# A change to a kernel

A Trainium2 kernel in raw Bass. Each change is traced through the code before it is run; then its result is given, and at the end why.

## The inputs

From the reference program:

~~~python
kernel_name = 'mk_xattn_ffn_d1_seqx_r8_75fbd6'
~~~

The reference program's inputs, by name, type and shape:

~~~text
x: float32 [2, 512, 128]
ctx_1024: float32 [2, 154, 128]
L0_xattn_ln_m_g: float32 [128]
L0_xattn_ln_m_b: float32 [128]
L0_xattn_ln_l_g: float32 [128]
L0_xattn_ln_l_b: float32 [128]
L0_xattn_Wq: float32 [128, 1024]
L0_xattn_Wkv: float32 [128, 2048]
L0_xattn_Wout: float32 [1024, 128]
L0_ffn_Wg: float32 [128, 8]
L0_ffn_W1: float32 [8, 128, 256]
L0_ffn_b1: float32 [8, 256]
L0_ffn_W2: float32 [8, 256, 128]
L0_ffn_b2: float32 [8, 128]
~~~

## The kernel

This version passes the check below. Parts that the changes do not touch are left out, as marked.

~~~python
from contextlib import ExitStack
import concourse.bass as bass
from concourse import mybir
F32 = mybir.dt.float32
F32R = mybir.dt.float32r
ALU = mybir.AluOpType
ACT = mybir.ActivationFunctionType
AX = mybir.AxisListType
P = 128
B, N, D = 2, 512, 128
M = 154
H, HD = 16, 64
PAIRS = H // 2
STEPS = PAIRS * B
J = N + M
# ... lines 16 to 21 stand in the diff
HC = HID // P
EPS = 1e-5
SCALE = HD ** -0.5
GROUPS = KT // 2
UNITS = 6
TURN = 32
RING = 8
# ... lines 29 to 47 stand in the diff
            return stack.enter_context(nc.sbuf_tensor(name, shape, dt))
        def ps(name, shape):
            return stack.enter_context(nc.psum_tensor(name, shape, F32))
        def sem(name):
            return stack.enter_context(nc.semaphore(name))
        x_tok = sb("x_tok", [P, B, QT, D])
        acc = x_tok
        ctx_tok = sb("ctx_tok", [CP, B, CT, D])
        rows = sb("rows", [E * HC + 4, P])
        cols = sb("cols", [P, E * HC + 4])
        ident = sb("ident", [P, P])
# ... lines 59 to 62 left out
        earlier = sb("earlier", [P, E, E])
        half_power = sb("half_power", [P, QT + CT])
        stats = sb("stats", [P, B, QT + CT, 6])
        moments = sb("moments", [P, B, QT + CT, 2])
        var_eps = sb("var_eps", [P, B, QT + CT])
        rstd = sb("rstd", [P, B, QT + CT])
        normed = sb("normed", [P, B, QT + CT, D])
        kv_t = sb("kv_t", [P, B, J])
        kv_hi = sb("kv_hi", [P, B, J], F32R)
# ... lines 72 to 74 left out
        wqk_lo = sb("wqk_lo", [P, 2, 2, P], F32R)
        wv_raw = sb("wv_raw", [P, 2 * P])
        wv_hi = sb("wv_hi", [P, 2, 2 * P], F32R)
# ... lines 78 to 84 stand in the diff
        probs = sb("probs", [P, RING, 2, N])
        psum_acc = sb("psum_acc", [P, 2, 2, N])
        recips = sb("recips", [P, 2, N])
        o_t = sb("o_t", [P, B, PAIRS, N])
        wout_sb = sb("wout_sb", [P, PAIRS, D])
# ... lines 90 to 110 left out
        sc = ps("sc", [P, 2, 2, N])
        mx = ps("mx", [P, 2, N])
        pj = ps("pj", [P, N])
        o_ps = ps("o_ps", [P, N])
        first_k = [sc[:, 0, half, :] for half in range(2)]
        x1_ps = [mx[:, 0, :], o_ps[:, :]]
# ... lines 117 to 129 left out
        cols_ready = sem("cols_ready")
# ... lines 131 to 133 left out
        rstd_ready = sem("rstd_ready")
        normed_ready = sem("normed_ready")
        normed1_ready = sem("normed1_ready")
        norm_turned = sem("norm_turned")
        kv_ready = sem("kv_ready")
        kv_hi_ready = sem("kv_hi_ready")
        kv_lo_ready = sem("kv_lo_ready")
        wqk_hi_ready = sem("wqk_hi_ready")
        wqk_split = sem("wqk_split")
        wqk0_hi_ready = sem("wqk0_hi_ready")
        wqk0_split = sem("wqk0_split")
        wv0_hi_ready = sem("wv0_hi_ready")
        wv0_split = sem("wv0_split")
        wv_hi_ready = sem("wv_hi_ready")
        wv_split = sem("wv_split")
        q_ready = sem("q_ready")
        k_ready = sem("k_ready")
        v_ready = sem("v_ready")
        q_hi_done = sem("q_hi_done")
        q_lo_done = sem("q_lo_done")
        k_hi_done = sem("k_hi_done")
        k_lo_done = sem("k_lo_done")
        v_copied = sem("v_copied")
        mx_ready = sem("mx_ready")
        max_done = sem("max_done")
        neg_ready = sem("neg_ready")
        neg_turned = sem("neg_turned")
        row_done = sem("row_done")
# ... lines 162 to 167 left out
        sum_copied = sem("sum_copied")
        recip_done = sem("recip_done")
        o_norm = sem("o_norm")
        out_proj = sem("out_proj")
        x1_ready = sem("x1_ready")
# ... lines 173 to 176 left out
        x2_hi = sem("x2_hi")
        x2_lo = sem("x2_lo")
        logits_ready = sem("logits_ready")
        gate_sub = sem("gate_sub")
        gate_exp = sem("gate_exp")
        score_ready = sem("score_ready")
        score_turned = sem("score_turned")
        score_copied = sem("score_copied")
# ... lines 185 to 188 left out
        y_ready = sem("y_ready")
        acc_v = sem("acc_v")
        stored = sem("stored")
        block = stack.enter_context(nc.Block())
        wq_pair = wq.rearrange("d (r c) -> d r c", c=P)
# ... lines 194 to 202 stand in the diff
                sp.dma_start(x_tok[:, b], x[b].rearrange("(t p) d -> p t d", p=P)).then_inc(x_in[b], 16)
                if b == 0:
                    sp.dma_start(ctx_tok[:, :, :, :].rearrange("p b t d -> p (b t) d"),
                                 ctx_in.rearrange("b (t p) d -> p (b t) d", p=CP)).then_inc(ctx_loaded, 16)
            sp.dma_start(rows[0:E * HC, :], b1.rearrange("e (c p) -> (e c) p", p=P)).then_inc(rows_loaded, 16)
# ... lines 208 to 228 left out
            sp.dma_start(w2_sb[:, :, :], w2.rearrange("e (c p) d -> p (e c) d", p=P)).then_inc(tail_loaded, 16)
            sp.dma_start(wg_sb[:, :], wg).then_inc(tail_loaded, 16)
            sp.dma_start(b2_sb[:, :], b2).then_inc(tail_loaded, 16)
            for e in range(2):
                load_w1(e)
# ... lines 234 to 247 stand in the diff
                pe.matmul(out_ap, st_hi, mv_hi, start=True, stop=False)
                pe.matmul(out_ap, st_hi, mv_lo, start=False, stop=False)
                return pe.matmul(out_ap, st_lo, mv_hi, start=False, stop=True)
            def project_q(n, bank=pj):
                b, w = batch_of(n), pair_of(n) % 2
                three(bank[:, :], wqk_hi[:, w, 0, :], wqk_lo[:, w, 0, :], kv_hi[:, b, 0:N], kv_lo[:, b, 0:N]) \
                    .then_inc(q_ready, 1)
            def project_k(n, half, bank=pj):
# ... lines 256 to 270 stand in the diff
                pe.wait_ge(k_hi_done, 2 * n + (1 if u < QT else 2))
                tiles = [u] if u < QT else [2 * (u - QT), 2 * (u - QT) + 1]
# ... lines 273 to 285 stand in the diff
                    pe.wait_ge(q_lo_done, s + 1)
                    pe.wait_ge(k_lo_done, 2 * (s + 1))
                e = s * KT + kt
                if e >= 2:
                    pe.wait_ge(exp_done, e - 1)
                at = slice(kt * KP, (kt + 1) * KP)
                for k_part, q_part in ((0, 0), (0, 1), (1, 0)):
                    for h in range(2):
                        r = slice(h * HD, (h + 1) * HD)
                        pe.matmul(sc[0:KP, kt % 2, h, :], k_pair[r, s % QKB, k_part, at],
                                  q_pair[r, s % QKB, q_part, :], start=(k_part + q_part == 0), stop=False)
            def shift(s, g):
                if g == 0:
                    pe.wait_ge(row_done, s + 1)
                for n in range(4):
                    r = slice(n * TURN, (n + 1) * TURN)
                    mm = pe.matmul(sc[0:KP, n // 2, n % 2, :], ones_r[r, :], max_row[r, s % 2, :],
# ... lines 303 to 319 stand in the diff
                pe.wait_ge(added, (KT - 1) * (s + 1))
                for h in range(2):
                    mm = pe.matmul(bank[h * HD:(h + 1) * HD, :], ones[0:KP, :], psum_acc[0:KP, s % 2, h, :],
                                   start=True, stop=True)
                mm.then_inc(sum_ready, 1)
            pe.wait_ge(consts, 1)
            pe.wait_ge(rows_loaded, 16 * 5)
# ... lines 327 to 335 stand in the diff
                        at = slice((n - QT) * CP, (n - QT + 1) * CP)
                        mm = pe.transpose(bank[:, 1, at], normed[0:CP, b, n, :], ident[0:CP, 0:CP])
                    if n in (QT - 1, QT + CT - 1):
                        mm.then_inc(norm_turned, 1)
            turn_inputs(0, mx)
            pe.wait_ge(kv_lo_ready, 1)
            pe.wait_ge(wqk0_split, 1)
            project_q(0)
            project_k(0, 0, first_k[0])
# ... lines 345 to 417 stand in the diff
                        pe.wait_ge(v_copied, v_count(*v_thirds(s, 0)))
# ... lines 419 to 424 stand in the diff
                pv(s, 1)
# ... lines 426 to 437 stand in the diff
                if made:
                    lead(s + 2, 1)
                shift(s, 2)
                if made:
                    if s >= 1:
                        pe.wait_ge(sum_copied, s)
                    else:
                        pe.wait_ge(k_lo_done, 2 * (s + 2) + 1)
# ... lines 446 to 467 stand in the diff
                    pe.wait_ge(sum_copied, STEPS - 1)
                for t in range(QT):
                    mm = pe.transpose(pj[:, t * P:(t + 1) * P], normed[:, b, t, :], ident[:, :])
                mm.then_inc(x2_turned, 1)
# ... lines 472 to 485 stand in the diff
            def bias_term(b):
                pe.wait_ge(score_copied, b + 1)
                pe.wait_ge(x2_lo, b + 1)
                for t in range(QT):
                    mm = pe.matmul(pj[:, t * P:(t + 1) * P], score_t[:, b, t * P:(t + 1) * P],
# ... lines 491 to 505 left out
            def expert_out(g):
                e = g % E
                if g >= 2:
                    pe.wait_ge(acc_v, QT * (g - 1))
                else:
                    pe.wait_ge(gate_sub if g else x1_ready, 1)
                pe.wait_ge(relu_done, HC * (g + 1))
                for t in range(QT):
                    for c in range(HC):
# ... lines 515 to 548 stand in the diff
        def _(act):
            act.dma_start(wqk_raw[:, 0, 0], wq_pair[:, 0]).then_inc(wqk_loaded[0], 16)
            act.dma_start(wqk_raw[:, 0, 1], wkv_pair[:, 0]).then_inc(wqk_loaded[0], 16)
# ... lines 552 to 554 left out
            def q_high(n):
                act.wait_ge(q_ready, n + 1)
                act.activation(q_pair[:, n % QKB, 0, :], pj[:, :], ACT.Copy, scale=SCALE).then_inc(q_hi_done, 1)
            def k_high(n, half, bank=pj):
# ... lines 559 to 567 stand in the diff
                act.wait_ge(shifted, s * GROUPS + kt // 2 + 1)
                if e >= RING:
                    act.wait_ge(pv_done, e - RING + 1)
                    r = e - RING
                    act.wait_ge(added, (KT - 1) * (r // KT) + max(r % KT, 1))
                act.activation(probs[0:KP, e % RING, :, :], sc[0:KP, kt % 2, :, :], ACT.Exp).then_inc(exp_done, 1)
            def copy_output(s):
                act.wait_ge(pv_done, KT * (s + 1))
                act.copy(o_t[:, batch_of(s), pair_of(s), :], o_ps[:, :]).then_inc(o_copied, 1)
# ... lines 577 to 585 left out
            def inputs_high(b):
                for i, at in enumerate([slice(0, N), slice(N, J)]):
                    act.wait_ge(kv_ready, 2 * b + i + 1)
                    act.copy(kv_hi[:, b, at], kv_t[:, b, at]).then_inc(kv_hi_ready, 1)
            inputs_high(0)
            q_high(0)
            k_high(0, 0, first_k[0])
# ... lines 593 to 615 stand in the diff
                if made:
                    q_high(s + 2)
                exponent(s, 1)
                if s >= 1:
                    copy_output(s - 1)
# ... lines 621 to 625 left out
                if made:
                    k_high(s + 2, 0)
                exponent(s, 3)
                if s >= 1:
                    copy_sum(s - 1)
                exponent(s, 4)
# ... lines 632 to 645 stand in the diff
                    act.wait_ge(y_ready, (n - FR) // HC + 1)
                act.activation(relu_ring[:, n % FR, :], hid_ps[:, n % 4, :], ACT.Relu,
                               bias=cols[:, n % (E * HC):n % (E * HC) + 1]).then_inc(relu_done, 1)
            def copy_scores(b):
# ... lines 650 to 655 stand in the diff
                for c in range(HC):
# ... lines 657 to 667 stand in the diff
            own = [0]
            def chained(op):
# ... lines 670 to 679 left out
            def apply_norm(b, tiles):
                for n, tile in tiles:
                    r = tile.shape[0]
                    dve.tensor_scalar(normed[0:r, b, n, :], tile, moments[0:r, b, n, 0:1],
                                      rstd[0:r, b, n:n + 1], ALU.subtract, ALU.mult).then_inc(normed_ready, 1)
            def q_low(n):
                dve.wait_ge(q_hi_done, n + 1)
                dve.scalar_tensor_tensor(q_pair[:, n % QKB, 1, :], pj[:, :], SCALE,
                                         q_pair[:, n % QKB, 0, :].bitcast(F32),
                                         ALU.mult, ALU.subtract).then_inc(q_lo_done, 1)
            def k_low(n, half, bank=pj):
                dve.wait_ge(k_hi_done, 2 * n + half + 1)
# ... lines 692 to 708 stand in the diff
                for copy in range(2):
                    dve.tensor_reduce(neg_max[:, copy, :, 0:QT], part_max[:, :, :, :].rearrange("p a h t -> p h t a"),
                                      AX.X, ALU.min).then_inc(neg_ready, 1)
# ... lines 712 to 718 stand in the diff
                dve.wait_ge(exp_done, e + 1)
                dve.wait_ge(added, (KT - 1) * s + kt - 1)
                dve.tensor_tensor(psum_acc[0:KP, s % 2, :, :], psum_acc[0:KP, s % 2, :, :],
                                  probs[0:KP, e % RING, :, :], ALU.add).then_inc(added, 1)
            def reciprocal(s, c):
                dve.wait_ge(sum_copied, s + 1)
                at = recips[:, s % 2, c * P:(c + 1) * P]
                dve.reciprocal(at, at).then_inc(recip_done, 1)
            chained(dve.memset(moments[:, :, :, :], 1.0))
            dve.memset(neg_max[:, :, :, :], 0.0)
            def input_tiles(b):
                return [(t, x_tok[:, b, t, :]) for t in range(QT)] + \
                       [(QT + t, ctx_tok[:, b, t, :]) for t in range(CT)]
# ... lines 732 to 750 left out
            inputs_gained(0, mx)
            dve.wait_ge(wqk0_hi_ready, 1)
            dve.tensor_tensor(wqk_lo[:, 0, :, :], wqk_raw[:, 0, :, :], wqk_hi[:, 0, :, :].bitcast(F32),
                              ALU.subtract).then_inc(wqk0_split, 1)
            for i, at in enumerate([slice(0, N), slice(N, J)]):
# ... lines 756 to 808 stand in the diff
            def x1_and_moments(b, bank):
                dve.wait_ge(out_proj, b + 1)
                dve.tensor_tensor(acc[:, b].rearrange("p t d -> p (t d)"), bank,
                                  x_tok[:, b].rearrange("p t d -> p (t d)"), ALU.add).then_inc(x1_ready, 1)
                dve.wait_ge(x1_ready, b + 1)
# ... lines 814 to 816 left out
            def norm_x1(b):
                dve.wait_ge(rstd_ready, B + b + 1)
                apply_norm(b, [(t, acc[:, b, t, :]) for t in range(QT)])
# ... lines 820 to 829 left out
            def gate_end(b):
# ... lines 831 to 845 left out
                chained(dve.scalar_tensor_tensor(g_top[:, b], g_rank[:, b], float(TOPK), g_prob[:, b],
                                                 ALU.is_lt, ALU.mult))
                chained(dve.tensor_reduce(g_tsum[:, b, :], g_top[:, b], AX.X, ALU.add))
                chained(dve.reciprocal(g_trec[:, b, :], g_tsum[:, b, :]))
                dve.tensor_tensor(score[:, b], g_top[:, b],
                                  g_trec[:, b, :].unsqueeze(2).to_broadcast([P, QT, E]), ALU.mult) \
# ... lines 852 to 857 stand in the diff
            def add_expert(g):
                b, e = g // E, g % E
# ... lines 860 to 889 stand in the diff
        def _(pool):
            pool.memset(ident[:, :], 0.0).then_inc(setup_p, 1)
# ... lines 892 to 903 left out
            def split_qk(p):
# ... lines 905 to 909 left out
                pool.tensor_tensor(wqk_lo[:, p % 2, :, :], wqk_raw[:, p % 2, :, :],
                                   wqk_hi[:, p % 2, :, :].bitcast(F32), ALU.subtract).then_inc(wqk_split, 1)
            for b in range(B):
                pool.wait_ge(var_ready, 2 * (b + 1))
                pool.tensor_tensor(rstd[:, b, :], var_eps[:, b, :], half_power[:, :], ALU.pow) \
# ... lines 915 to 929 stand in the diff
                                   ALU.subtract).then_inc(kv_lo_ready, 1)
# ... lines 931 to 937 stand in the diff
                                   ALU.subtract).then_inc(wv_split, 1)
            def split_w1(e):
# ... lines 940 to 944 left out
            def gather(s, kt):
                e = s * KT + kt
                pool.wait_ge(exp_done, e + 1)
                if kt == 1:
                    if s >= 2:
                        pool.wait_ge(sum_ready, s - 1)
                    first = probs[0:KP, (e - 1) % RING, :, :]
                else:
                    pool.wait_ge(added, (KT - 1) * s + kt - 1)
                    first = psum_acc[0:KP, s % 2, :, :]
                pool.tensor_tensor(psum_acc[0:KP, s % 2, :, :], first, probs[0:KP, e % RING, :, :], ALU.add) \
                    .then_inc(added, 1)
            def normalise(s):
                pool.wait_ge(o_copied, s + 1)
                pool.wait_ge(recip_done, RC * (s + 1))
# ... lines 960 to 973 stand in the diff
                    normalise(s - 2)
# ... lines 975 to 982 stand in the diff
                    normalise(STEPS - 1)
                pool.wait_ge(var_ready, 2 * B + b + 1)
                pool.tensor_tensor(rstd[:, b, 0:QT], var_eps[:, b, 0:QT], half_power[:, 0:QT], ALU.pow) \
                    .then_inc(rstd_ready, 1)
# ... lines 987 to 1004 left out
~~~

## The check

Each version is built for the chip and then run in the instruction-level simulator with its race detector on. The run must end, and the outputs must be finite and agree with the reference within bounds. A version can fail by a data race, a semaphore race, a deadlock, NaN or inf, wrong values, a read of memory that it has not written, or a refusal by the build. The simulator fills memory that was never written with NaN and refuses most reads of bytes that still belong to an earlier tile.

## Change 1, to the kernel above

~~~diff
--- before.py
+++ after.py
@@ -16,6 +16,8 @@
 QT = N // P
 KT = 6
 KP = J // KT
+KW = 4 * KP
+KR = J - KW
 CT = 2
 CP = M // CT
 E, HID, TOPK = 8, 256, 2
@@ -29,19 +31,20 @@
 QKB = 3
 RC = 4
 FR = 6
+NORMED0 = 2 * QT + CT
 def pair_of(s):
     return 2 * (s // 4) + s % 2
 def batch_of(s):
     return s // 2 % 2
 def v_thirds(s, sub):
-    j, b = s // 4 + 1, batch_of(s)
-    if j >= PAIRS // 2 or sub == 2:
+    n = s // 2 + 1
+    if n >= STEPS // 2 or sub == 2:
         return None
     if s % 2 == 0:
-        return j, b, sub
-    return (j, b, 2) if sub == 1 else None
-def v_count(j, b, third):
-    return (j * B + b) * 3 + third + 1
+        return n, sub
+    return (n, 2) if sub == 1 else None
+def v_count(n, third):
+    return n * 3 + third + 1
 def xattn_moe(nc, x, ctx_in, g_m, b_m, g_l, b_l, wq, wkv, wout, wg, w1, b1, w2, b2, out):
     with ExitStack() as stack:
         def sb(name, shape, dt=F32):
@@ -78,7 +81,7 @@
         wv_lo = sb("wv_lo", [P, 2, 2 * P], F32R)
         q_pair = sb("q_pair", [P, QKB, 2, N], F32R)
         k_pair = sb("k_pair", [P, QKB, 2, J], F32R)
-        v_sb = sb("v_sb", [P, 2, B, KT, 2 * P])
+        v_sb = sb("v_sb", [P, 2, KT, 2 * P])
         part_max = sb("part_max", [P, 2, 2, QT])
         neg_max = sb("neg_max", [P, 2, 2, TURN])
         max_row = sb("max_row", [P, 2, N], F32R)
@@ -194,9 +197,9 @@
         wkv_pair = wkv.rearrange("d (r c) -> d r c", c=P)
         wkv_two = wkv.rearrange("d (r c) -> d r c", c=2 * P)
         def k_cols(part):
-            return slice(N, J) if part else slice(0, N)
+            return slice(KW, J) if part else slice(0, KW)
         def k_width(part):
-            return J - N if part else N
+            return KR if part else KW
         @block.sync
         def _(sp):
             for b in range(B):
@@ -234,14 +237,17 @@
             for s in range(STEPS):
                 if s % 4 < 2 and pair_of(s) + 2 < PAIRS:
                     load_qk(pair_of(s) + 2)
-                if s % 4 == 1 and s // 4 + 2 < PAIRS // 2:
+                if s % 4 == 2 and s // 4 + 2 < PAIRS // 2:
                     load_v(s // 4 + 2)
                 if s >= 4 and s - 2 < E:
                     load_w1(s - 2)
-            for b in range(B):
-                sp.wait_ge(acc_v, QT * E * (b + 1))
-                sp.dma_start(out[b].rearrange("(t p) d -> p t d", p=P), acc[:, b]).then_inc(stored, 16)
-            sp.wait_ge(stored, 16 * B)
+            sp.wait_ge(acc_v, QT * E)
+            sp.dma_start(out[0].rearrange("(t p) d -> p t d", p=P), acc[:, 0]).then_inc(stored, 16)
+            for t in range(0, QT, 2):
+                sp.wait_ge(acc_v, QT * (B * E - 1) + t + 2)
+                sp.dma_start(out[1].rearrange("(t p) d -> p t d", p=P)[:, t:t + 2], acc[:, 1, t:t + 2]) \
+                  .then_inc(stored, 16)
+            sp.wait_ge(stored, 16 * 3)
         @block.tensor
         def _(pe):
             def three(out_ap, st_hi, st_lo, mv_hi, mv_lo):
@@ -256,15 +262,16 @@
                 b, w = batch_of(n), pair_of(n) % 2
                 three(bank[:, 0:k_width(half)], wqk_hi[:, w, 1, :], wqk_lo[:, w, 1, :], kv_hi[:, b, k_cols(half)],
                       kv_lo[:, b, k_cols(half)]).then_inc(k_ready, 1)
-            def project_v(j, b, third, bank=pj):
+            def project_v(n, third, bank=pj):
+                b, w = n % B, n // B % 2
                 for i in range(2):
                     kt = third * 2 + i
                     at = slice(kt * KP, (kt + 1) * KP)
                     mm = three(bank[0:KP, i * 2 * P:(i + 1) * 2 * P], kv_hi[:, b, at], kv_lo[:, b, at],
-                               wv_hi[:, j % 2, :], wv_lo[:, j % 2, :])
+                               wv_hi[:, w, :], wv_lo[:, w, :])
                 mm.then_inc(v_ready, 1)
-            def lead(n, u):
-                if n * UNITS + u > 0:
+            def lead(n, u, banks=mx):
+                if n * UNITS + u > 0 and banks is mx:
                     pe.wait_ge(max_done, n * UNITS + u)
                 if u == 0:
                     pe.wait_ge(q_hi_done, n + 1)
@@ -273,13 +280,13 @@
                 for i, t in enumerate(tiles):
                     for h in range(2):
                         r = slice(h * HD, (h + 1) * HD)
-                        to = mx[:, h, :] if u < QT else mx[:, h, i * M:(i + 1) * M]
+                        to = banks[:, h, 0:KW] if u < QT else banks[:, h, i * KR:(i + 1) * KR]
                         mm = pe.matmul(to, q_pair[r, n % QKB, 0, t * P:(t + 1) * P],
                                        k_pair[r, n % QKB, 0, k_cols(u >= QT)], start=True, stop=True)
                 mm.then_inc(mx_ready, 1)
             def turn_max(n):
                 pe.wait_ge(neg_ready, 2 * (n + 1))
-                pe.transpose(pj[:, 0:P], neg_max[:, :, :, :].rearrange("p a h c -> p (a h c)"), ident[:, :]) \
+                pe.transpose(mx[:, 0, 0:P], neg_max[:, :, :, :].rearrange("p a h c -> p (a h c)"), ident[:, :]) \
                   .then_inc(neg_turned, 1)
             def dots(s, kt):
                 if kt == 0:
@@ -303,17 +310,16 @@
                                    start=False, stop=True)
                 mm.then_inc(shifted, 1)
             def pv(s, kt):
-                p, b = pair_of(s), batch_of(s)
-                j = p // 2
+                p = pair_of(s)
                 if kt == 0:
-                    pe.wait_ge(v_copied, v_count(j, b, 2))
+                    pe.wait_ge(v_copied, v_count(s // 2, 2))
                     if s >= 1:
                         pe.wait_ge(o_copied, s)
                 e = s * KT + kt
                 pe.wait_ge(exp_done, e + 1)
                 for h in range(2):
                     at = (p % 2) * P + h * HD
-                    mm = pe.matmul(o_ps[h * HD:(h + 1) * HD, :], v_sb[0:KP, j % 2, b, kt, at:at + HD],
+                    mm = pe.matmul(o_ps[h * HD:(h + 1) * HD, :], v_sb[0:KP, s // 2 % 2, kt, at:at + HD],
                                    probs[0:KP, e % RING, h, :], start=(kt == 0), stop=(kt == KT - 1))
                 mm.then_inc(pv_done, 1)
             def total(s, bank=pj):
@@ -327,9 +333,13 @@
             pe.transpose(o_ps[:, 0:E * HC + 4], rows[:, :], ident[0:E * HC + 4, 0:E * HC + 4]) \
               .then_inc(cols_turned, 1)
             def turn_inputs(b, bank):
-                normalised = normed1_ready if b else normed_ready
                 for n in range(QT + CT):
-                    pe.wait_ge(normalised, n + 1)
+                    if b == 0:
+                        pe.wait_ge(normed_ready, n + 1)
+                    elif n < QT:
+                        pe.wait_ge(normed_ready, QT + CT + n + 1)
+                    else:
+                        pe.wait_ge(normed1_ready, n - QT + 1)
                     if n < QT:
                         mm = pe.transpose(bank[:, 0, n * P:(n + 1) * P], normed[:, b, n, :], ident[:, :])
                     else:
@@ -345,73 +355,76 @@
             pe.wait_ge(kv_lo_ready, 2)
             project_k(0, 1, first_k[1])
             lead(0, 0)
-            turn_inputs(1, sc[:, 1])
-            pe.wait_ge(cols_ready, 1)
-            pe.wait_ge(wv0_split, 1)
-            project_v(0, 0, 0, o_ps)
-            lead(0, 1)
+            lead(0, 1, sc[:, 1])
+            pe.wait_ge(max_done, 1)
+            lead(0, 2)
             pe.wait_ge(q_lo_done, 1)
             pe.wait_ge(wqk_split, 1)
             project_q(1)
-            lead(0, 2)
-            pe.wait_ge(k_lo_done, 1)
-            project_k(1, 0, first_k[0])
-            lead(0, 3)
+            pe.wait_ge(max_done, 2)
+            lead(0, 3, sc[:, 1])
+            pe.wait_ge(cols_ready, 1)
+            pe.wait_ge(wv0_split, 1)
+            project_v(0, 0, o_ps)
             pe.wait_ge(k_lo_done, 2)
-            project_k(1, 1, first_k[1])
+            turn_inputs(1, sc[:, 0])
+            pe.wait_ge(max_done, 3)
+            lead(0, 4)
             pe.wait_ge(v_copied, 1)
-            project_v(0, 0, 1, o_ps)
-            lead(0, 4)
+            project_v(0, 1, o_ps)
+            pe.wait_ge(max_done, 4)
+            lead(0, 5, sc[:, 1])
+            pe.wait_ge(v_copied, 2)
+            project_v(0, 2, o_ps)
+            pe.wait_ge(kv_ready, 2 * B)
+            dots(0, 0)
+            pe.wait_ge(max_done, 5)
+            project_k(1, 1, mx[:, 1])
+            pe.wait_ge(v_copied, 3)
+            project_k(1, 0, o_ps)
+            turn_max(0)
+            pe.wait_ge(max_done, 6)
+            dots(0, 1)
+            shift(0, 0)
+            pe.wait_ge(k_lo_done, 4)
+            lead(1, 0)
+            pe.wait_ge(kv_lo_ready, 2 * B)
             pe.wait_ge(q_lo_done, 2)
-            project_v(0, 0, 2, pj)
-            lead(0, 5)
-            pe.wait_ge(v_copied, 2)
-            pe.wait_ge(kv_lo_ready, 2 * B)
-            project_v(0, 1, 0, o_ps)
-            pe.wait_ge(v_copied, 3)
-            turn_max(0)
-            lead(1, 0)
-            pe.wait_ge(v_copied, 4)
-            project_v(0, 1, 1, o_ps)
+            project_q(2)
             lead(1, 1)
-            pe.wait_ge(v_copied, 5)
-            project_v(0, 1, 2, o_ps)
-            pe.wait_ge(kv_ready, 2 * B)
-            pe.wait_ge(k_lo_done, 4)
-            for s in range(STEPS):
-                nxt, made = s + 1 < STEPS, s + 2 < STEPS
-                if nxt:
+            pe.wait_ge(q_lo_done, 3)
+            project_v(1, 0)
+            lead(1, 2)
+            for s in range(STEPS - 1):
+                made = s + 2 < STEPS
+                if s >= 1:
                     lead(s + 1, 2)
-                dots(s, 0)
-                dots(s, 1)
-                if nxt:
+                    dots(s, 0)
+                    dots(s, 1)
                     lead(s + 1, 3)
-                shift(s, 0)
-                if made:
-                    if s % 4 in (2, 3):
-                        pe.wait_ge(wqk_split, pair_of(s + 2))
-                    pe.wait_ge(row_done, s + 1)
-                    project_q(s + 2)
-                if s >= 1:
+                    shift(s, 0)
+                    if made:
+                        if s % 4 in (2, 3):
+                            pe.wait_ge(wqk_split, pair_of(s + 2))
+                        pe.wait_ge(k_lo_done, 2 * (s + 2))
+                        project_q(s + 2)
                     pv(s - 1, 4)
                     pv(s - 1, 5)
-                if v_thirds(s, 0):
-                    if s % 4 == 0:
-                        pe.wait_ge(wv_split, s // 4 + 1)
-                    pe.wait_ge(q_lo_done, s + 3)
-                    project_v(*v_thirds(s, 0))
-                if nxt:
-                    lead(s + 1, 4)
+                    if v_thirds(s, 0):
+                        if s % 4 == 2:
+                            pe.wait_ge(wv_split, s // 4 + 1)
+                        pe.wait_ge(q_lo_done, s + 3)
+                        project_v(*v_thirds(s, 0))
+                lead(s + 1, 4 if s >= 1 else 3)
                 dots(s, 2)
                 dots(s, 3)
-                if nxt:
-                    lead(s + 1, 5)
+                lead(s + 1, 5 if s >= 1 else 4)
                 shift(s, 1)
                 if v_thirds(s, 1):
                     if s >= 1:
                         pe.wait_ge(o_copied, s)
                     else:
-                        pe.wait_ge(v_copied, 6)
+                        pe.wait_ge(k_lo_done, 4)
                     project_v(*v_thirds(s, 1), o_ps)
                 if made:
                     if v_thirds(s, 0):
@@ -419,6 +432,10 @@
                     else:
                         pe.wait_ge(q_lo_done, s + 3)
                     project_k(s + 2, 0)
+                if s == 0:
+                    lead(1, 5)
+                if s >= 1:
+                    turn_max(s + 1)
                 if v_thirds(s, 1):
                     pe.wait_ge(v_copied, v_count(*v_thirds(s, 1)))
                 pv(s, 0)
@@ -426,12 +443,11 @@
                 if s >= 1:
                     if made:
                         pe.wait_ge(k_lo_done, 2 * (s + 2) + 1)
-                    else:
-                        pe.wait_ge(row_done, s + 1)
                     total(s - 1)
-                if s == STEPS - 1:
-                    break
+                else:
+                    turn_max(s + 1)
                 if made:
+                    pe.wait_ge(row_done, s + 2)
                     lead(s + 2, 0)
                 dots(s, 4)
                 dots(s, 5)
@@ -446,22 +462,17 @@
                     project_k(s + 2, 1)
                 pv(s, 2)
                 pv(s, 3)
-                if made:
-                    pe.wait_ge(k_lo_done, 2 * (s + 3))
-                else:
-                    pe.wait_ge(sum_copied, s)
-                turn_max(s + 1)
             def out_project(b, bank, tiles):
                 for t in tiles:
                     for r in range(PAIRS):
-                        if t == 0 and r == PAIRS - 1:
-                            pe.wait_ge(o_norm, STEPS if b else STEPS - 2)
+                        if t == 0 and r >= PAIRS - 2:
+                            pe.wait_ge(o_norm, (STEPS if b else STEPS - 2) - (PAIRS - 1 - r))
                         mm = pe.matmul(bank[:, t * P:(t + 1) * P], o_t[:, b, r, t * P:(t + 1) * P],
                                        wout_sb[:, r, :], start=(r == 0), stop=(r == PAIRS - 1))
                 if t == QT - 1:
                     mm.then_inc(out_proj, 1)
             def turn_x2(b):
-                pe.wait_ge(normed_ready, QT + CT + QT * (b + 1))
+                pe.wait_ge(normed_ready, NORMED0 + QT * (b + 1))
                 if b:
                     pe.wait_ge(acc_ready, 1)
                 else:
@@ -472,14 +483,14 @@
             def logits(b):
                 pe.wait_ge(x2_copied, b + 1)
                 if b:
-                    pe.wait_ge(x1_ready, 2)
+                    pe.wait_ge(score_copied, 1)
                 for t in range(QT):
                     mm = pe.matmul(logits_ps[b][:, t * E:(t + 1) * E], kv_t[:, b, t * P:(t + 1) * P], wg_sb[:, :],
                                    start=True, stop=True)
                 mm.then_inc(logits_ready, 1)
             def turn_scores(b):
                 pe.wait_ge(score_ready, b + 1)
-                pe.wait_ge(gate_sub if b else sum_copied, 2 if b else STEPS)
+                pe.wait_ge(gate_sub if b else x1_ready, 2)
                 for t in range(QT):
                     mm = pe.transpose(o_ps[0:E, t * P:(t + 1) * P], score[:, b, t, :], ident[:, :])
                 mm.then_inc(score_turned, 1)
@@ -515,34 +526,51 @@
                         mm = pe.matmul(mx[:, g % 2, t * P:(t + 1) * P],
                                        relu_ring[:, (g * HC + c) % FR, t * P:(t + 1) * P],
                                        w2_sb[:, e * HC + c, :], start=(c == 0), stop=(c == HC - 1))
+                    if g == B * E - 1 and t < QT - 1:
+                        mm.then_inc(y_ready, 1)
                 mm.then_inc(y_ready, 1)
+            s = STEPS - 1
+            dots(s, 0)
+            dots(s, 1)
+            shift(s, 0)
+            pv(s - 1, 4)
+            pv(s - 1, 5)
+            dots(s, 2)
+            dots(s, 3)
+            shift(s, 1)
             pe.wait_ge(tail_loaded, 16 * 4)
-            pe.wait_ge(max_done, UNITS * STEPS)
+            pe.wait_ge(row_done, STEPS)
             out_project(0, x1_ps[0], range(QT))
-            dots(STEPS - 1, 4)
-            dots(STEPS - 1, 5)
-            shift(STEPS - 1, 2)
-            for kt in range(2, KT):
-                pv(STEPS - 1, kt)
+            pv(s, 0)
+            pv(s, 1)
+            pe.wait_ge(sum_copied, s - 1)
+            total(s - 1)
+            dots(s, 4)
+            dots(s, 5)
+            shift(s, 2)
+            pv(s, 2)
+            pv(s, 3)
             turn_x2(0)
+            pv(s, 4)
+            pv(s, 5)
             logits(0)
             for g in range(B * E):
                 hidden(g)
                 if g == 0:
                     pe.wait_ge(o_copied, STEPS)
-                    total(STEPS - 1, o_ps)
-                if g % E == 1:
-                    turn_scores(g // E)
+                    total(s, o_ps)
                 if g >= 1:
                     expert_out(g - 1)
-                if g % E == 1:
+                if g == 2:
+                    pe.wait_ge(sum_copied, STEPS)
+                    out_project(1, x1_ps[1], range(QT))
+                if g % E == 3:
+                    turn_scores(g // E)
+                if g % E == 4:
                     bias_term(g // E)
-                if g == 2:
-                    pe.wait_ge(score_copied, 1)
-                    out_project(1, x1_ps[1], range(QT))
-                if g == 5:
+                if g == 6:
                     turn_x2(1)
-                if g == 6:
+                if g == 7:
                     logits(1)
             expert_out(B * E - 1)
         @block.scalar
@@ -559,9 +587,9 @@
                 act.wait_ge(k_ready, 2 * n + half + 1)
                 act.copy(k_pair[:, n % QKB, 0, k_cols(half)], bank[:, 0:k_width(half)]) \
                    .then_inc(k_hi_done, 1)
-            def copy_v(j, b, third, bank=pj):
-                act.wait_ge(v_ready, v_count(j, b, third))
-                act.copy(v_sb[0:KP, j % 2, b, third * 2:third * 2 + 2].rearrange("p k c -> p (k c)"),
+            def copy_v(n, third, bank=pj):
+                act.wait_ge(v_ready, v_count(n, third))
+                act.copy(v_sb[0:KP, n % 2, third * 2:third * 2 + 2].rearrange("p k c -> p (k c)"),
                          bank[0:KP, :]).then_inc(v_copied, 1)
             def exponent(s, kt):
                 e = s * KT + kt
@@ -593,23 +621,21 @@
             k_high(0, 1, first_k[1])
             act.wait_ge(wv_loaded, 16)
             act.copy(wv_hi[:, 0, :], wv_raw[:, :]).then_inc(wv0_hi_ready, 1)
+            q_high(1)
+            copy_v(0, 0, o_ps)
             g = E * HC
             act.wait_ge(norm_turned, 3)
-            act.activation(kv_t[:, 1, 0:N], sc[:, 1, 0, :], ACT.Identity, bias=cols[:, g + 1:g + 2],
+            act.activation(kv_t[:, 1, 0:N], sc[:, 0, 0, :], ACT.Identity, bias=cols[:, g + 1:g + 2],
                            scale=cols[:, g:g + 1]).then_inc(kv_ready, 1)
             act.wait_ge(norm_turned, 4)
-            act.activation(kv_t[:, 1, N:J], sc[:, 1, 1, 0:M], ACT.Identity, bias=cols[:, g + 3:g + 4],
+            act.activation(kv_t[:, 1, N:J], sc[:, 0, 1, 0:M], ACT.Identity, bias=cols[:, g + 3:g + 4],
                            scale=cols[:, g + 2:g + 3]).then_inc(kv_ready, 1)
-            copy_v(0, 0, 0, o_ps)
+            copy_v(0, 1, o_ps)
             inputs_high(1)
-            q_high(1)
-            k_high(1, 0, first_k[0])
-            k_high(1, 1, first_k[1])
-            copy_v(0, 0, 1, o_ps)
-            copy_v(0, 0, 2, pj)
-            copy_v(0, 1, 0, o_ps)
-            copy_v(0, 1, 1, o_ps)
-            copy_v(0, 1, 2, o_ps)
+            copy_v(0, 2, o_ps)
+            act.wait_ge(k_ready, 4)
+            act.copy(k_pair[:, 1, 0, k_cols(1)], mx[:, 1, 0:KR]).then_inc(k_hi_done, 1)
+            act.copy(k_pair[:, 1, 0, k_cols(0)], o_ps[:, 0:KW]).then_inc(k_hi_done, 1)
             for s in range(STEPS):
                 made = s + 2 < STEPS
                 exponent(s, 0)
@@ -632,14 +658,14 @@
                 if made:
                     k_high(s + 2, 1)
                 exponent(s, 5)
-            copy_output(STEPS - 1)
             def gate_exp_of(b):
                 act.wait_ge(gate_sub, b + 1)
                 act.activation(g_exp[:, b], g_sub[:, b], ACT.Exp).then_inc(gate_exp, 1)
             def copy_x2(b):
                 act.wait_ge(x2_turned, b + 1)
+                act.copy(kv_hi[:, b, 0:N], pj[:, :]).then_inc(x2_hi, 1)
+                act.wait_ge(x2_lo, b + 1)
                 act.copy(kv_t[:, b, 0:N], pj[:, :]).then_inc(x2_copied, 1)
-                act.copy(kv_hi[:, b, 0:N], pj[:, :]).then_inc(x2_hi, 1)
             def relu(n):
                 act.wait_ge(hid_ready, n + 1)
                 if n >= FR:
@@ -650,6 +676,7 @@
                 act.wait_ge(score_turned, b + 1)
                 act.copy(score_t[:, b, :], o_ps[0:E, :]).then_inc(score_copied, 1)
             copy_x2(0)
+            copy_output(STEPS - 1)
             gate_exp_of(0)
             act.wait_ge(added, (KT - 1) * (STEPS - 1) + 1)
             for g in range(B * E):
@@ -657,11 +684,11 @@
                     relu(g * HC + c)
                 if g == 0:
                     copy_sum(STEPS - 1, o_ps)
-                if g % E == 1:
+                if g % E == 4:
                     copy_scores(g // E)
-                if g == 5:
+                if g == 6:
                     copy_x2(1)
-                if g == 6:
+                if g == 7:
                     gate_exp_of(1)
         @block.vector
         def _(dve):
@@ -692,17 +719,17 @@
                 at = k_cols(half)
                 dve.tensor_tensor(k_pair[:, n % QKB, 1, at], bank[:, 0:k_width(half)],
                                   k_pair[:, n % QKB, 0, at].bitcast(F32), ALU.subtract).then_inc(k_lo_done, 1)
-            def reduce_max(n, u):
+            def reduce_max(n, u, banks=mx):
                 dve.wait_ge(mx_ready, n * UNITS + u + 1)
                 if u == 0 and n >= 1:
                     dve.wait_ge(neg_ready, 2 * n)
                 if u < QT:
-                    dve.tensor_reduce(part_max[:, 0, :, u], mx[:, :, :], AX.X, ALU.max, negate=True) \
+                    dve.tensor_reduce(part_max[:, 0, :, u], banks[:, :, 0:KW], AX.X, ALU.max, negate=True) \
                        .then_inc(max_done, 1)
                 else:
                     t = 2 * (u - QT)
                     dve.tensor_reduce(part_max[:, 1, :, t:t + 2],
-                                      mx[:, :, 0:2 * M].rearrange("p h (t m) -> p h t m", m=M), AX.X, ALU.max,
+                                      banks[:, :, 0:2 * KR].rearrange("p h (t m) -> p h t m", m=KR), AX.X, ALU.max,
                                       negate=True).then_inc(max_done, 1)
             def join_max(n):
                 dve.wait_ge(max_done, UNITS * (n + 1))
@@ -712,7 +739,7 @@
             def spread_max(n):
                 dve.wait_ge(neg_turned, n + 1)
                 dve.tensor_tensor(max_row[:, n % 2, :].rearrange("p (t c) -> p t c", t=QT),
-                                  pj[:, 0:P].unsqueeze(1).to_broadcast([P, QT, P]),
+                                  mx[:, 0, 0:P].unsqueeze(1).to_broadcast([P, QT, P]),
                                   sel[:, :].unsqueeze(2).to_broadcast([P, QT, P]), ALU.mult).then_inc(row_done, 1)
             def gather(s, kt):
                 e = s * KT + kt
@@ -756,53 +783,59 @@
                 dve.wait_ge(kv_hi_ready, i + 1)
                 dve.tensor_tensor(kv_lo[:, 0, at], kv_t[:, 0, at], kv_hi[:, 0, at].bitcast(F32),
                                   ALU.subtract).then_inc(kv_lo_ready, 1)
+            dve.wait_ge(rstd_ready, 2)
+            apply_norm(1, input_tiles(1)[0:QT])
             reduce_max(0, 0)
             q_low(0)
-            dve.wait_ge(wv0_hi_ready, 1)
-            dve.tensor_tensor(wv_lo[:, 0, :], wv_raw[:, :], wv_hi[:, 0, :].bitcast(F32),
-                              ALU.subtract).then_inc(wv0_split, 1)
-            reduce_max(0, 1)
+            reduce_max(0, 1, sc[:, 1])
             k_low(0, 0, first_k[0])
+            k_low(0, 1, first_k[1])
             reduce_max(0, 2)
-            k_low(0, 1, first_k[1])
-            reduce_max(0, 3)
-            q_low(1)
+            reduce_max(0, 3, sc[:, 1])
             reduce_max(0, 4)
-            reduce_max(0, 5)
+            reduce_max(0, 5, sc[:, 1])
             join_max(0)
-            k_low(1, 0, first_k[0])
             dve.wait_ge(sel_ready, 1)
             spread_max(0)
-            reduce_max(1, 0)
-            k_low(1, 1, first_k[1])
-            reduce_max(1, 1)
-            for s in range(STEPS):
-                nxt, made = s + 1 < STEPS, s + 2 < STEPS
-                if nxt:
+            dve.wait_ge(k_hi_done, 4)
+            dve.tensor_tensor(k_pair[:, 1, 1, k_cols(1)], mx[:, 1, 0:KR], k_pair[:, 1, 0, k_cols(1)].bitcast(F32),
+                              ALU.subtract).then_inc(k_lo_done, 1)
+            q_low(1)
+            dve.tensor_tensor(k_pair[:, 1, 1, k_cols(0)], o_ps[:, 0:KW], k_pair[:, 1, 0, k_cols(0)].bitcast(F32),
+                              ALU.subtract).then_inc(k_lo_done, 1)
+            for u in range(2):
+                reduce_max(1, u)
+            for s in range(STEPS - 1):
+                made = s + 2 < STEPS
+                if s >= 1:
                     reduce_max(s + 1, 2)
                     reduce_max(s + 1, 3)
                 if made:
                     q_low(s + 2)
                 if s >= 2:
+                    reciprocal(s - 2, 1)
                     reciprocal(s - 2, 2)
-                if nxt:
-                    reduce_max(s + 1, 4)
-                    reduce_max(s + 1, 5)
-                    join_max(s + 1)
-                if made:
+                if s == 0:
+                    reduce_max(1, 2)
+                    reduce_max(1, 3)
+                reduce_max(s + 1, 4)
+                if s == 0:
                     k_low(s + 2, 0)
+                reduce_max(s + 1, 5)
+                join_max(s + 1)
+                if made and s >= 1:
+                    k_low(s + 2, 0)
+                spread_max(s + 1)
                 if s >= 2:
                     reciprocal(s - 2, 3)
-                if s == STEPS - 1:
-                    break
                 if made:
                     reduce_max(s + 2, 0)
                     reduce_max(s + 2, 1)
                     k_low(s + 2, 1)
                 if s >= 1:
                     reciprocal(s - 1, 0)
-                    reciprocal(s - 1, 1)
-                spread_max(s + 1)
+            for c in range(1, RC):
+                reciprocal(STEPS - 3, c)
             for c in range(RC):
                 reciprocal(STEPS - 2, c)
             gather(STEPS - 1, 3)
@@ -852,6 +885,7 @@
                    .then_inc(score_ready, 1)
             def add_bias(b):
                 dve.wait_ge(bias_ready, b + 1)
+                dve.wait_ge(acc_v, QT * (E * b + 3))
                 dve.tensor_tensor(acc[:, b].rearrange("p t d -> p (t d)"), pj[:, :],
                                   acc[:, b].rearrange("p t d -> p (t d)"), ALU.add).then_inc(acc_ready, 1)
                 dve.wait_ge(acc_ready, b + 1)
@@ -860,30 +894,34 @@
                 dve.wait_ge(y_ready, g + 1)
                 if e >= 1:
                     dve.wait_ge(acc_v, QT * g)
+                else:
+                    dve.wait_ge(score_ready, b + 1)
                 for t in range(QT):
+                    if g == B * E - 1 and t >= 1:
+                        dve.wait_ge(y_ready, g + 1 + t)
                     dve.scalar_tensor_tensor(acc[:, b, t, :], mx[:, g % 2, t * P:(t + 1) * P],
                                              score[:, b, t, e:e + 1], acc[:, b, t, :], ALU.mult, ALU.add) \
                        .then_inc(acc_v, 1)
             x1_and_moments(0, x1_ps[0])
+            norm_x1(0)
             gather(STEPS - 1, 4)
-            norm_x1(0)
             gather(STEPS - 1, 5)
             split_x2(0)
             gate_start(0)
-            gate_end(0)
             for c in range(RC):
                 reciprocal(STEPS - 1, c)
+            gate_end(0)
             for g in range(B * E):
-                if g % E == 0:
+                add_expert(g)
+                if g % E == 2:
                     add_bias(g // E)
-                add_expert(g)
                 if g == 1:
                     x1_and_moments(1, x1_ps[1])
                 if g == 2:
                     norm_x1(1)
-                if g == 4:
+                if g == 5:
                     split_x2(1)
-                if g == 5:
+                if g == 6:
                     gate_start(1)
                     gate_end(1)
         @block.gpsimd
@@ -915,15 +953,16 @@
                     .then_inc(rstd_ready, 1)
             split_qk(1)
             pool.wait_ge(rstd_ready, B)
-            for n in range(QT + CT):
-                tile = x_tok[:, 1, n, :] if n < QT else ctx_tok[:, 1, n - QT, :]
-                r = tile.shape[0]
-                pool.tensor_scalar(normed[0:r, 1, n, :], tile, moments[0:r, 1, n, 0:1],
-                                   rstd[0:r, 1, n:n + 1], ALU.subtract, ALU.mult).then_inc(normed1_ready, 1)
+            for n in range(QT, QT + CT):
+                pool.tensor_scalar(normed[0:CP, 1, n, :], ctx_tok[:, 1, n - QT, :], moments[0:CP, 1, n, 0:1],
+                                   rstd[0:CP, 1, n:n + 1], ALU.subtract, ALU.mult).then_inc(normed1_ready, 1)
             pool.wait_ge(consts, 3)
             pool.tensor_tensor(sel4[:, 0:2, :], sel4[:, 0:2, :], sel4[:, 2:4, :], ALU.add).then_inc(setup_p, 1)
             pool.wait_ge(setup_p, 5)
             pool.tensor_tensor(sel[:, :], sel4[:, 0, :], sel4[:, 1, :], ALU.add).then_inc(sel_ready, 1)
+            pool.wait_ge(wv0_hi_ready, 1)
+            pool.tensor_tensor(wv_lo[:, 0, :], wv_raw[:, :], wv_hi[:, 0, :].bitcast(F32), ALU.subtract) \
+                .then_inc(wv0_split, 1)
             for i, at in enumerate([slice(0, N), slice(N, J)]):
                 pool.wait_ge(kv_hi_ready, 2 + i + 1)
                 pool.tensor_tensor(kv_lo[:, 1, at], kv_t[:, 1, at], kv_hi[:, 1, at].bitcast(F32),
@@ -931,7 +970,7 @@
             def split_v(j):
                 pool.wait_ge(wv_loaded, 16 * (j + 1))
                 if j >= 2:
-                    pool.wait_ge(v_copied, v_count(j - 2, 1, 2))
+                    pool.wait_ge(v_copied, v_count(2 * j - 3, 2))
                 pool.tensor_copy(wv_hi[:, j % 2, :], wv_raw[:, :]).then_inc(wv_hi_ready, 1)
                 pool.wait_ge(wv_hi_ready, j)
                 pool.tensor_tensor(wv_lo[:, j % 2, :], wv_raw[:, :], wv_hi[:, j % 2, :].bitcast(F32),
@@ -960,14 +999,12 @@
                 o = o_t[:, batch_of(s), pair_of(s), :]
                 pool.tensor_tensor(o, o, recips[:, s % 2, :], ALU.mult).then_inc(o_norm, 1)
             split_v(1)
-            for s in range(STEPS):
+            for s in range(STEPS - 1):
                 gather(s, 1)
                 gather(s, 2)
-                if s == STEPS - 1:
-                    break
                 if s % 4 in (1, 2) and s // 4 + 1 < PAIRS // 2:
                     split_qk(2 * (s // 4) + 2 + (s % 4 == 2))
-                if s % 4 == 1 and s // 4 + 2 < PAIRS // 2:
+                if s % 4 == 3 and s // 4 + 2 < PAIRS // 2:
                     split_v(s // 4 + 2)
                 gather(s, 3)
                 if s >= 2:
@@ -975,8 +1012,11 @@
                 gather(s, 4)
                 if s >= 4 and s - 4 < E:
                     split_w1(s - 4)
+                if s == STEPS - 2:
+                    normalise(s - 1)
                 gather(s, 5)
-            normalise(STEPS - 3)
+            gather(STEPS - 1, 1)
+            gather(STEPS - 1, 2)
             normalise(STEPS - 2)
             for b in range(B):
                 if b:
~~~

### Trace

1. Hunks in order.
- Constants: KP = 111, KW = 444, KR = 222, NORMED0 = 10; `v_thirds` goes to n = s//2 + 1, and `v_count` takes n.
- `v_sb` shrinks to two slots; `k_cols` splits at 444.
- Sync: `load_v` timing; `out` stored in three DMAs.
- PE: `lead` gets `banks`; `turn_max` moves from `pj` to `mx[:, 0]`; new prologue, loop and tail; `y_ready` per tile for g = 15.
- ACT: new prologue order, `copy_x2` reordered, tail positions.
- DVE: `reduce_max` banks, `spread_max` from `mx[:, 0]`, `add_bias` after expert 2, per-tile waits in `add_expert`.
- Pool: only two normed tiles for batch 1, `wv0_split`, last step unrolled.

2. Widths. `banks[:, h, 0:KW]` takes 444 of 512 fp32, and two tiles of 222 take 444. Each stays in one bank. 444 + 222 = 666 = J, so the k halves cover all keys, and both halves of batch 0 are projected after `kv_lo_ready` 2. Closed.

3. Is V's slot free? At s = 2k the copy of n = k+1 fills slot (k+1)%2, last read by pv(2k-1, 5). PE issues `pv(s - 1, 5)` before `project_v`, and matmuls complete in program order, so `v_ready` covers the read. Batch n%2 and weight slot n//2%2 match s//2%2 and s//4%2. Split_v(2) waits v_count(1, 2) = 6, copied during s = 1. Closed.

4. `normed_ready` in the prologue: 6 from batch 0, then 4 from `apply_norm(1, ...)`, so PE's waits 7..10 fit, and normed1_ready 1, 2 comes from Pool. `turn_x2(0)` wants 14 and `turn_x2(1)` 18, which norm_x1 supplies. Closed.

5. Prologue banks. `lead(0, 1, sc[:, 1])` is the first write of sc[:, 1]. lead(0, 3) waits max_done 2, lead(0, 5) waits 4, dots(0, 1) waits 6. turn_inputs(1, sc[:, 0]) waits k_lo_done 2, after first_k's readers; dots(0, 0) waits kv_ready 4. project_k(1, 1) enters mx[:, 1] after max_done 5. `project_k(1, 0, o_ps)` waits v_copied 3. Halves arrive reversed, so does lead(1, 0)'s k_hi_done 3 mean only half 1? Yes, but `pe.wait_ge(k_lo_done, 4)` precedes it, and DVE's k_low follows k_hi_done 4. Closed by that line.

6. `turn_max` in mx[:, 0]: neg_ready 2(n+1) follows all six reductions. The next lead into mx waits row_done: shift(0, 0) supplies row_done 1 for lead(1, 0), and `pe.wait_ge(row_done, s + 2)` precedes lead(s+2, 0). Closed.

7. `pj` at s = 14, where `made` is false: total(13) has no explicit k_lo wait. Its last readers are k_high and k_low(15, 1). lead(15, 4) waits k_hi_done 32; turn_max(15) waits neg_ready 32, incremented by DVE after k_low(15, 1) on its strict FIFO. At s = 15, `pe.wait_ge(sum_copied, s - 1)` guards total(14). Closed, on DVE order.

8. Tail at s = 15. out_project(0) waits o_norm 13 for r = 6 (s = 12) and 14 for r = 7 (s = 13). r = 5 is s = 9; total(13) has waited added 70, beyond Pool's normalise(11). Does o_norm 14 depend on something behind it? Pool's normalise(13) needs o_copied 14 and recip_done 56. DVE reaches 56 with `for c in range(1, RC): reciprocal(STEPS - 3, c)`, before it waits for sum_copied 15. No cycle. added 76, 77 come from Pool and 78..80 from DVE, each after a wait on its predecessor.

9. `copy_x2` now writes kv_t last. ACT waits x2_lo 1, set by split_x2(0), whose body is left out. bias_term waits x2_lo before overwriting `pj`, which fits a split that reads `pj`; the body itself cannot be checked. PE reaches shift(15, 2), turn_x2(0) and pv(15, 5) before logits(0), so gather(15, 5) and split_x2(0) are not blocked, and copy_output(15) then finds pv_done 96.

10. Expert loop. o_ps: total(15) at g = 0, out_project(1) at g = 2 after sum_copied 16, turn_scores(0) at g = 3 after x1_ready 2, logits(1) at g = 7 after score_copied 1, turn_scores(1) at g = 11 after gate_sub 2. For DVE's add_bias(0) after expert 2: bias_term(0) at PE g = 4 needs score_copied 1, which ACT gives after relu 8 and 9, which need y_ready 2. expert_out(3) needs acc_v 8, already given. add_bias waits acc_v 12 = three experts. At b = 1, acc_v 44 = 11 experts. DVE's split_x2(1) after expert 5 needs turn_x2(1) at PE g = 6, whose expert_out(5) needs acc_v 16. No deadlock.

11. Counts at g = 15. Tiles t = 0, 1, 2 each increment by `if g == B * E - 1 and t < QT - 1: mm.then_inc(y_ready, 1)`, then t = 3 increments: y_ready 16, 17, 18, 19. DVE waits 16 at t = 0 and `g + 1 + t` = 17, 18, 19 later. The counts agree, and each tile's columns are complete when read.

12. Is the bank free while DVE reads? PE writes `mx[:, g % 2, t * P:(t + 1) * P]`, with g % 2 = 1, so all four tiles lie in mx[:, 1]: 4 x 128 fp32 = 2048 bytes, one bank, all 128 partitions. After y_ready 16, DVE reads mx[:, 1, 0:128] while PE goes straight to the t = 1 matmuls into mx[:, 1, 128:256]. expert_out waits only at its head (acc_v 56, relu_done 32); the t loop shows no wait on DVE. So PE's t = 1 write and DVE's t = 0 read are unordered in one bank and quadrant. The Trainium skill's PSUM page says such accesses collide even at disjoint columns, with an error and wrong reads, and that guarding must be by bank, not address.

13. Could timing or an indirect wait separate them? PE's last wait precedes tile 0, so nothing holds tile 1 back; DVE's next wait, y_ready 17, comes after its t = 0 read. For t = 3 the read is safe, for t = 0..2 it is not. For g < 15 the single y_ready comes after all four tiles, and the next write of that bank waits acc_v QT*(g-1). Only the last expert is exposed.

14. Stores. out[1] halves wait acc_v 62 and 64; t = 0 gives 60 + 2, t = 2 gives 64. out[0] waits 32, after add_bias(0). `stored` reaches 48 = 16 * 3. Closed.

15. Weighing: prologue, V slots, counts and deadlock checks close. The open fault is in expert_out(15): a PE write and a DVE read of mx[:, 1] that nothing orders, a PSUM bank conflict. Columns are disjoint, so values alone may agree; the detector should meet the conflict. The remaining doubt is the left-out split_x2 and whether the detector judges PSUM by bank.

Verdict before the run: it fails with a data race (chance of passing: 20 in 100).

### Result

The version failed with a data race.

~~~text
PsumBankConflict: PSUM bank conflict (core 0): DVE READ(mx) and the earlier PE WRITE(mx) both use PSUM bank 5, partitions 0-31, and nothing orders them: the earlier instruction is PE instruction #1885 and engine DVE is only synchronized with PE instructions through #1879.
Prior Instruction I-2752 :  PE Matmult out=[dt.float32@mx_set+896:[[1024, 128], [1, 128]]] in=[dt.float32@w2_sb_set+1920:[[2048, 128], [1, 128]], dt.float32@probs_set+896:[[8192, 128], [1, 128]]] start_tensor_calc=False stop_tensor_calc=True tile_size=(128, 128) tile_position=(0, 0)  update:S[y_ready]++1
Current Instruction I-4267 : DVE TensorScalarPtr wait:S[acc_v]>=60 out=[dt.float32@x_tok_set+512:[[1024, 128], [1, 128]]] in=[dt.float32@mx_set+512:[[1024, 128], [1, 128]], dt.float32@score_set+39:[[64, 128], [1, 1]], dt.float32@x_tok_set+512:[[1024, 128], [1, 128]]] op0=AluOpType.mult reverse0=False op1=AluOpType.add reverse1=False apply_transpose=False is_tensor_scalar_addr=False is_scalar_tensor_tensor=True is_tensor_tensor_scan=False negate_second_output=False  update:S[acc_v]++1
~~~

## Trying a fix

Steps 12 and 13 found this fault. `mx_set+896` in PE #1885 is tile t = 3 of expert 15; `mx_set+512` in the DVE read is tile 0, waited only through #1879. Both are `mx[:, 1]`, bank 5. Separate banks keep the per-tile signals.

~~~diff
--- before.py
+++ after.py
@@ -524,5 +524,6 @@
                 for t in range(QT):
                     for c in range(HC):
-                        mm = pe.matmul(mx[:, g % 2, t * P:(t + 1) * P],
+                        to = sc[:, t // 2, t % 2, 0:P] if g == B * E - 1 else mx[:, g % 2, t * P:(t + 1) * P]
+                        mm = pe.matmul(to,
                                        relu_ring[:, (g * HC + c) % FR, t * P:(t + 1) * P],
                                        w2_sb[:, e * HC + c, :], start=(c == 0), stop=(c == HC - 1))
@@ -900,5 +901,6 @@
                     if g == B * E - 1 and t >= 1:
                         dve.wait_ge(y_ready, g + 1 + t)
-                    dve.scalar_tensor_tensor(acc[:, b, t, :], mx[:, g % 2, t * P:(t + 1) * P],
+                    y = sc[:, t // 2, t % 2, 0:P] if g == B * E - 1 else mx[:, g % 2, t * P:(t + 1) * P]
+                    dve.scalar_tensor_tensor(acc[:, b, t, :], y,
                                              score[:, b, t, e:e + 1], acc[:, b, t, :], ALU.mult, ALU.add) \
                        .then_inc(acc_v, 1)
~~~

Each tile of expert 15 gets its own bank of `sc`, written before its `y_ready` count and not again. `hid_ps` likely lies in `sc`; `relu_done` 32 ends its last reads, and `acc_v` 56 follows earlier DVE reads. No count or space total changes. The left-out users of `sc` are the new risk, and a value fault could still be hidden behind the race, but the simulation had already reached the last expert. Chance of passing: 88 in 100.

The patched version passed the check.

The run confirms that the conflict on `mx[:, 1]` is gone; the patched version was not run on a chip. This is a cure: tiles of g = 15 lie in four separate banks of `sc`, and the signals per tile, the overlap and the split store stay. It gives up nothing of the change. That `hid_ps` lies in `sc` was a guess at left-out lines, and the pass does not prove it.

## Why change 1 failed

The message and the Trainium skill's PSUM page give the same rule: two engines on one bank and quadrant must be ordered, whether or not their columns are disjoint. In the original kernel the one `y_ready` increment after the t loop protected the read, since PE had then finished all four tiles.

By the PSUM page a chip could be harmed too, if the accesses overlap in time: an error and wrong reads (not run).

The trace in hindsight. The forecast before the run was right. Steps 12 and 13 decided it; step 11's counts agree and the patched version keeps them.

Step 2 is false in "both halves of batch 0 are projected after `kv_lo_ready` 2": `project_k(0, 0, first_k[0])` follows only `kv_lo_ready` 1, enough for columns 0 to 443.

Step 8 is false in "each after a wait on its predecessor": `gather` with kt = 1 (`added` 76) waits `sum_ready`, not `added`.

Step 13's "the next write of that bank waits acc_v QT*(g-1)" holds only if g is the writer. For reader g the next writer is g + 2, which waits QT*(g+1).

Step 9 rested on the left-out `split_x2`. The failing run settles step 15's doubt about the detector: between two engines it judges PSUM by bank and partitions. The patched version keeps the lines of the steps marked closed and changes only where the tiles of the last expert are written and read.

To carry over. When one completion signal for a PSUM bank is split into a signal per tile, check whether the producer still writes that bank, in the same quadrant of 32 partitions, while the consumer reads an earlier tile; disjoint columns do not separate them.
